# Gated cross-attention with rotary embedding, then a quantised gated feed-forward layer

A Trainium2 kernel in raw Bass, and a series of changes to it. Each change is traced through the code, then its result is given.

The first block walks 32 token tiles, four per batch: the vector engine normalises and rotates, the tensor engine forms query, key and value products in PSUM, the scalar engine copies the values and the transposed query and key out, and query and key are split into three bf16 parts. The second block computes attention in units of four heads with the output projection and residual, while the feed-forward weights are quantised and transposed. The third block runs the gate and up products over four pairs of eleven slots, sharing the SiLU products between the vector engine and gpsimd through small rings of buffers. The last block applies the down projection and stores the result. Inside a block, order between engines comes from hand-placed semaphore counts, and loads on the sync queue signal theirs in steps of 16.

## The inputs

The reference program's inputs, by name, type and shape:

~~~text
x: float32 [8, 512, 256]
ctx_1024: float32 [8, 512, 256]
g_xattn: float32 [1]
g_ffn: float32 [1]
L0_xattn_Wq: float32 [256, 256]
L0_xattn_bq: float32 [256]
L0_xattn_Wk: float32 [256, 256]
L0_xattn_bk: float32 [256]
L0_xattn_Wv: float32 [256, 256]
L0_xattn_bv: float32 [256]
L0_xattn_Wo: float32 [256, 256]
L0_xattn_bo: float32 [256]
L0_ffn_clip_x: float32 [1]
L0_ffn_clip_down: float32 [1]
L0_ffn_w_gate: float32 [704, 256]
L0_ffn_w_up: float32 [704, 256]
L0_ffn_w_down: float32 [256, 704]
~~~

## The kernel

This version passes the check below. Parts that the changes do not touch are left out, as marked.

~~~python
from contextlib import ExitStack
import numpy as np
import concourse.bass as bass
from concourse import mybir
F32 = mybir.dt.float32
BF16 = mybir.dt.bfloat16
ALU = mybir.AluOpType
ACT = mybir.ActivationFunctionType
AX = mybir.AxisListType
B, S, D = 8, 512, 256
H, HD = 16, 16
INNER = 704
P = 128
NT = B * S // P
TPB = S // P
KC = D // P
HPU = 4
UPB = H // HPU
NU = B * UPB
TERMS_Q = (0, 0, 0, 1, 1, 2)
TERMS_K = (0, 1, 2, 0, 1, 0)
NTERM = len(TERMS_Q)
ROWS = NTERM * HD
MROWS = 2
EPS = 1e-5
QMAX = 127.0
MAGIC = 12582912.0
SCALE = HD ** -0.5
NI = INNER // P
REST = INNER - NI * P
NIC = NI + 1
NROW = 2 * NIC + KC * NIC * P // D
PAIRS = NT // 8
SLOTS = 2 * NI + 1
DMA = 16
# ... lines 36 to 44 left out
def is_first(b):
    return isinstance(b, int) and b == 0
# ... lines 47 to 50 left out
def build(nc, a, scratch, out_dram):
    top = ExitStack()
    with top:
        def sb(stack, name, shape, dt=F32):
            return stack.enter_context(nc.sbuf_tensor(name, shape, dt))
        def ps(stack, name, shape, dt=F32):
            return stack.enter_context(nc.psum_tensor(name, shape, dt))
        def sem(name):
            return top.enter_context(nc.semaphore(name))
        X = sb(top, "X", [P, NT, D])
        V = sb(top, "V", [P, NT, D])
# ... lines 62 to 79 left out
        WD = NROW - KC
# ... lines 81 to 85 left out
        LN_CONST = (0.5, 0.25, 1.0 / D, EPS, -0.5)
# ... lines 87 to 92 left out
        LN_STEPS = 9
# ... lines 94 to 127 left out
        NLOAD = 2 * NTERM * DMA
# ... lines 129 to 186 left out
        NSTORE = 3 * DMA
# ... lines 188 to 190 left out
            def body(b):
                for i in range(TPB):
                    step(TPB * b + i, i, False)
# ... lines 194 to 196 left out
        def behind(T, n):
            return not isinstance(T, int) or T >= n
        CONSTS = 6
        with nc.Block() as block:
            @block.sync
            def _(sp):
# ... lines 203 to 208 left out
                def body(b, unit=None):
                    for hf in range(2):
                        if not is_first(b):
                            sp.wait_ge(v_ready, TPB * (b - 1) + 2 * hf + 2)
                            sp.dma_start(ctx[hf][:], ctx_v[:, :, bass.ds(b * S + hf * 2 * P, 2 * P)]).then_inc(ctx_in[hf], DMA)
                            store(b - 1, hf)
                        if unit is not None:
                            load_unit(sp, 0, unit, (hf,))
# ... lines 217 to 226 left out
                load_x(1, TPB, 2 * TPB)
                sp.dma_start(ctx[1][:], ctx_v[:, :, 2 * P:4 * P]).then_inc(ctx_in[1], DMA)
                sp.dma_start(gates[:], a["gates"].partition_broadcast(P)).then_inc(gate_in, DMA)
                load_x(2, 2 * TPB, 5 * TPB)
                load_x(3, 5 * TPB, 8 * TPB)
                body(0)
                for row, name in ((0, "w_gate"), (NIC, "w_up")):
                    sp.dma_start(wf[:, row:row + NI, :], a[name][0:NI * P, :].rearrange("(c p) n -> p c n", p=P)).then_inc(late_in, DMA)
                    for lo in (0, REST):
                        sp.dma_start(wf[lo:lo + REST, row + NI, :], a[name][NI * P:INNER, :]).then_inc(late_in, DMA)
                wd_v = a["w_down"].rearrange("(c p) n -> p c n", p=P)
                sp.dma_start(wd[:, :, 0:INNER], wd_v).then_inc(late_in, DMA)
                sp.dma_start(wd[:, :, INNER:NIC * P], wd_v[:, :, NI * P:INNER]).then_inc(late_in, DMA)
                sp.dma_start(wo_raw[:], a["woT"].rearrange("(c p) n -> p c n", p=P)).then_inc(late_in, DMA)
                sp.dma_start(bo_raw[:], a["bo"].partition_broadcast(P)).then_inc(late_in, DMA)
                sp.dma_start(bv_col[:], a["bv_col"]).then_inc(late_in, DMA)
                with sp.Fori(1, B - 2) as b:
                    body(b)
# ... lines 245 to 251 left out
            def _(pe):
                def step(T, b, i, tail):
                    r = i % 2
                    if not tail:
# ... lines 256 to 259 left out
                            last = nc.tensor.transpose(xT_ps[r][:, c * P:(c + 1) * P], xn[r][:, c * P:(c + 1) * P], ident[:])
                        last.then_inc(xT_ready, 1)
                        if behind(T, 2):
                            pe.wait_ge(rot_ready, T - 1)
                            pe.wait_ge(v_kept, T - 1)
                        nc.tensor.matmul(qk_ps[r][:], onesb[:], b_parts[:], start=True, stop=False, skip_group_check=True)
                        hf, at = i // 2, (i % 2) * P
                        if i % 2 == 0:
                            pe.wait_ge(ctx_in[hf], DMA * (b + 1))
                        for c in range(KC):
                            nc.tensor.matmul(qk_ps[r][:, D:2 * D], ctx[hf][:, c, at:at + P], wkv[:, c, 0:D], start=False,
                                             stop=(c == KC - 1), skip_group_check=True)
                        for c in range(KC):
                            last = nc.tensor.matmul(v_ps[r][:, 0:D], ctx[hf][:, c, at:at + P], wkv[:, c, D:2 * D], start=(c == 0), stop=(c == KC - 1))
                        last.then_inc(v_ready, 1)
                        pe.wait_ge(xnT_ready, T + 1)
                        for c in range(KC):
                            last = nc.tensor.matmul(qk_ps[r][:, 0:D], xnT[r][:, c, :], wq[:, c, :], start=False,
                                                    stop=(c == KC - 1), skip_group_check=True)
                        last.then_inc(qk_ready, 1)
                    if behind(T, 1):
                        q = (i - 1) % 2
                        pe.wait_ge(roped, T)
                        if behind(T, 3):
                            pe.wait_ge(r1_ready, T - 2)
                        for c in range(4):
                            last = nc.tensor.transpose(qkT_ps[q][:, c * P:(c + 1) * P], qk[q][:, c * P:(c + 1) * P], ident[:])
                        last.then_inc(qkT_ready, 1)
                def body(b):
                    for i in range(TPB):
                        step(TPB * b + i, b, i, False)
                pe.wait_ge(const_ready, CONSTS)
                pe.wait_ge(b_ready, 3)
                pe.wait_ge(kv_in, DMA)
                pe.wait_ge(q_in, 2 * DMA)
                over_batches(pe, body, B, False)
                step(NT, B, 0, True)
            @block.scalar
            def _(act):
                def step(T, b, i, tail):
                    r = i % 2
                    if tail < 1:
                        act.wait_ge(xT_ready, T + 1)
                        if behind(T, 2):
                            act.wait_ge(qk_ready, T - 1)
                        nc.scalar.activation(xnT[r][:], xT_ps[r][:, 0:D].rearrange("p (c t) -> p c t", c=KC), ACT.Copy).then_inc(xnT_ready, 1)
                        act.wait_ge(v_ready, T + 1)
                        nc.scalar.activation(V[:, bass.ds(T, 1), :].rearrange("p o d -> p (o d)"), v_ps[r][:, 0:D], ACT.Copy).then_inc(v_kept, 1)
                    if behind(T, 2):
                        j = (i - 2) % TPB
                        act.wait_ge(r1_ready, T - 1)
                        nc.scalar.activation(parts[j // 2][1][:, :, (j % 2) * P:(j % 2 + 1) * P], r1[r][:], ACT.Copy).then_inc(mid_ready, 1)
                    if behind(T, 1) and tail < 2:
                        j = (i - 1) % TPB
                        act.wait_ge(qkT_ready, T)
                        if j % 2 == 0 and behind(T, TPB + 1):
                            act.wait_ge(stored[j // 2], NSTORE * b)
                        nc.scalar.activation(parts[j // 2][0][:, :, (j % 2) * P:(j % 2 + 1) * P],
                                             qkT_ps[j % 2][:].rearrange("p (c t) -> p c t", c=4), ACT.Copy).then_inc(hi_ready, 1)
                def body(b):
                    for i in range(TPB):
                        step(TPB * b + i, b, i, 0)
                act.wait_ge(gate_in, DMA)
                nc.scalar.activation(tanhg[:], gates[:, 0:2], ACT.Tanh).then_inc(tanh_ready, 1)
                nc.scalar.activation(clipe[:], gates[:, 2:4], ACT.Exp, scale=-1.0).then_inc(tanh_ready, 1)
                over_batches(act, body, B, False)
                step(NT, B, 0, 1)
                step(NT + 1, B, 1, 2)
            @block.vector
            def _(dve):
                def step(T, i, tail):
                    r = i % 2
                    if not tail:
                        if behind(T, 2):
                            dve.wait_ge(xT_ready, T - 1)
                        nc.vector.tensor_scalar(xn[r][:], X[:, bass.ds(T, 1), :].rearrange("p o d -> p (o d)"),
                                                mean[:, bass.ds(T, 1)], rstd[:, bass.ds(T, 1)], ALU.subtract, ALU.mult).then_inc(xn_ready, 1)
                    if behind(T, 1) and tail < 2:
                        j = (i - 1) % TPB
# ... lines 339 to 348 left out
                        nc.vector.tensor_tensor(rs_v[:, :, 0:hh], src[:, :, hh:HD], sin_v[:, :, 0:hh], ALU.mult)
                        nc.vector.tensor_tensor(rs_v[:, :, hh:HD], src[:, :, 0:hh], sin_v[:, :, hh:HD], ALU.mult).then_inc(rot_ready, 1)
                    if behind(T, 2):
                        j = (i - 2) % TPB
# ... lines 353 to 358 left out
                def statistics(b, i):
                    for t in (2 * i, 2 * i + 1):
                        nc.vector.bn_stats(stats[:, bass.ds(TPB * b + t, 1), :].rearrange("p o s -> p (o s)"),
                                           X[:, bass.ds(TPB * b + t, 1), :].rearrange("p o d -> p (o d)")).then_inc(stats_ready[0], 1)
                def body(b):
                    dve.wait_ge(ln_ready[0], b + 1)
                    for i in range(TPB):
                        step(TPB * b + i, i, 0)
                        if not is_last(b):
                            if i < 2:
                                statistics(b + 1, i)
                            if i == 2:
                                ln_moments(nc.vector, dve, 0, b + 1)
                            if i == 3 and not is_first(b):
                                nc.vector.tensor_reduce(wmax[:, bass.ds(2 * (b - 1), 2)], wf[:, bass.ds(2 * (b - 1), 2), :], op=ALU.max,
                                                        axis=AX.X, apply_absolute_value=True)
                        elif i < KC:
                            nc.vector.tensor_reduce(wmax[:, WD + i:WD + i + 1], wd[:, i, 0:INNER], op=ALU.max, axis=AX.X,
                                                    apply_absolute_value=True).then_inc(w_step, 1)
                dve.wait_ge(ln_const_ready, len(LN_CONST))
                dve.wait_ge(x_in[0], DMA)
                for i in range(2):
                    statistics(0, i)
                ln_moments(nc.vector, dve, 0, 0)
                dve.wait_ge(bias_in, DMA)
                nc.vector.tensor_copy(b_hi[:], b_raw[:]).then_inc(b_step, 1)
                dve.wait_ge(b_step, 1)
                nc.vector.tensor_tensor(b_r1[:], b_raw[:], b_hi[:], ALU.subtract).then_inc(b_step, 1)
                dve.wait_ge(b_step, 2)
                nc.vector.tensor_copy(b_mid[:], b_r1[:]).then_inc(b_step, 1)
                dve.wait_ge(b_step, 3)
                nc.vector.tensor_tensor(b_lo[:], b_r1[:], b_mid[:], ALU.subtract).then_inc(b_step, 1)
                dve.wait_ge(b_step, 4)
                for row, part in ((0, b_hi), (32, b_mid), (64, b_lo)):
                    nc.vector.tensor_copy(b_parts[row:row + 32, :], part[row:row + 32, :]).then_inc(b_ready, 1)
                dve.wait_ge(q_in, 2 * DMA)
                dve.wait_ge(x_in[1], DMA)
                body(0)
                dve.wait_ge(x_in[2], DMA)
                dve.wait_ge(x_in[3], DMA)
                dve.wait_ge(late_in, 11 * DMA)
                with dve.Fori(1, B - 1) as b:
                    body(b)
                body(B - 1)
                step(NT, 0, 1)
                step(NT + 1, 1, 2)
                dve.wait_ge(tanh_ready, 2)
                nc.vector.tensor_scalar(clips[:], clipe[:], 1.0, QMAX, ALU.add, ALU.mult).then_inc(clip_step, 1)
                dve.wait_ge(clip_step, 1)
                nc.vector.reciprocal(clips[:], clips[:])
                dve.wait_ge(w_step, KC)
                for lo, hi in ((0, 2 * NIC), (WD, NROW)):
                    last = nc.vector.tensor_scalar(wscale[:, lo:hi], wmax[:, lo:hi], 1.0 / QMAX, None, ALU.mult)
                last.then_inc(w_step, 1)
                dve.wait_ge(w_step, KC + 1)
                for lo, hi in ((0, 2 * NIC), (WD, NROW)):
                    nc.vector.reciprocal(winv[:, lo:hi], wscale[:, lo:hi])
            @block.gpsimd
            def _(pool):
                def step(T, i, tail):
                    if behind(T, 1) and tail < 2:
                        q = (i - 1) % 2
                        pool.wait_ge(rot_ready, T)
                        if behind(T, 3):
                            pool.wait_ge(qkT_ready, T - 2)
                        nc.gpsimd.tensor_tensor(qk[q][:], rc[q][:], rs[q][:], ALU.add).then_inc(roped, 1)
                    if behind(T, 2):
                        j = (i - 2) % TPB
                        pool.wait_ge(mid_ready, T - 1)
                        nc.gpsimd.tensor_tensor(parts[j // 2][2][:, :, (j % 2) * P:(j % 2 + 1) * P], r1[i % 2][:],
                                                parts[j // 2][1][:, :, (j % 2) * P:(j % 2 + 1) * P], ALU.subtract).then_inc(lo_ready, 1)
                def body(b):
                    for i in range(TPB):
                        step(TPB * b + i, i, 0)
                        if i == 2 and not is_last(b):
                            ln_power(pool, 0, b + 1)
                nc.gpsimd.memset(b_raw[:], 0.0).then_inc(b_zero, 1)
                for i, value in enumerate(LN_CONST):
                    nc.gpsimd.memset(ln_const[:, i, :], value).then_inc(ln_const_ready, 1)
                for m, value in ((ident, 0.0), (identb, 0.0), (onesf, 1.0), (onesb, 1.0)):
                    nc.gpsimd.memset(m[:], value).then_inc(const_ready, 1)
                pool.wait_ge(const_ready, 4)
                for m in (ident, identb):
# ... lines 442 to 509 left out
        NWT = 5
# ... lines 511 to 514 left out
        with nc.Block() as block:
# ... lines 516 to 522 left out
                def body(b):
                    for g in range(UPB):
                        u = UPB * b + g
                        nb, ng = (b + 1, g - 1) if g else (b, 3)
                        if not (is_last(b) and g):
                            if not (is_first(b) and g == 0):
                                sp.wait_ge(st_ready, 16 * u)
                            load_unit(sp, nb, ng)
                        if not (is_last(b) and g == 3):
                            max_rows(u + 1, (g + 1) % UPB)
# ... lines 533 to 629 left out
                def body(b):
                    for g in range(UPB):
                        u = UPB * b + g
                        mb, mg = (b, g + 2) if g < 2 else (b + 1, g - 2)
                        ahead = not (is_last(b) and g >= 2)
                        if ahead:
                            pe.wait_ge(unit_in[mg], NLOAD * (mb + 1))
                        pe.wait_ge(mrow_in[g], MROWS * DMA * (b + 1))
                        for kt in range(TPB):
                            for h in range(HPU):
                                if h == HPU // 2:
                                    if kt:
                                        weigh(b, g, kt - 1)
                                    elif not (is_first(b) and g == 0):
                                        weigh(*((b, g - 1) if g else (b - 1, 3)), 3)
                                scores(b, g, kt, h)
                                if ahead:
                                    query_scores(mb, mg, kt, h)
                            if is_last(b) and g >= 2 and 4 * (g - 2) + kt < NWT:
                                weight_transpose(4 * (g - 2) + kt)
                            if is_last(b) and g == 3 and kt == 1:
                                down_scales()
                            if kt == 0 and not (is_last(b) and g == 3):
                                max_transpose(b, g)
                            if not is_first(b):
                                if kt == 1 and g >= 2:
                                    project(b, g - 2)
                                if kt in (1, 2) and g == 1:
                                    attn_transpose(b, kt - 1)
                            if kt == 3 and not (is_first(b) and g == 0):
                                out_transpose(b, g)
# ... lines 661 to 702 left out
                def body(b):
                    for g in range(UPB):
                        for kt in range(TPB):
                            if kt == 1 and not (is_first(b) and g == 0):
                                take_out(b, g)
                            exps(b, g, kt, (0, 1))
                            if kt == 1 and not (is_last(b) and g == 3):
                                take_max(b, g)
                            if kt >= 2 and g == 1 and not is_first(b):
                                take_attn(b, kt - 2)
                            exps(b, g, kt, (2, 3))
# ... lines 714 to 719 left out
            def _(dve):
# ... lines 721 to 742 left out
                def x1_statistics(b, hf):
                    dve.wait_ge(x1_ready, 2 * (b - 1) + hf + 1)
                    for t in range(2):
                        T = TPB * (b - 1) + 2 * hf + t
                        nc.vector.bn_stats(stats[:, bass.ds(T, 1), :].rearrange("p o s -> p (o s)"),
                                           X[:, bass.ds(T, 1), :].rearrange("p o d -> p (o d)")).then_inc(stats_ready[1], 1)
                def x1_normalise(b):
                    dve.wait_ge(ln_ready[1], b + 1)
                    for t in range(TPB):
                        T = TPB * b + t
# ... lines 753 to 757 left out
                def body(b):
                    for g in range(UPB):
                        mb, mg = (b, g + 2) if g < 2 else (b + 1, g - 2)
                        ahead = not (is_last(b) and g >= 2)
                        for kt in range(TPB):
                            if ahead:
                                maxima(mb, mg, kt, (0, 1))
                            if kt == 0 and not (is_first(b) and g < 2):
                                normalise(b, g)
                            if kt == 2 and g >= 2 and not is_first(b):
                                residual(b, g - 2)
                            if ahead:
                                maxima(mb, mg, kt, (2, 3))
                            if kt == 3 and g >= 2 and not is_first(b):
                                x1_statistics(b, g - 2)
                            if g == 1 and kt == 2 and beyond_second(b):
                                x1_largest(b - 2)
                            if is_last(b) and g >= 2 and 4 * (g - 2) + kt < NWT:
                                keep_weights(4 * (g - 2) + kt)
                            if is_last(b) and g == 3 and kt == 1:
                                dve.wait_ge(ds_ready, 1)
                                nc.vector.tensor_scalar(dscale[:], mx_ps[1][:, 0:D], tanhg[:, 1:2], None, ALU.mult).then_inc(ds_read, 1)
                pieces = [(wgT[:].rearrange("p c (i q) -> p (c i) q", q=P), 0, 12), (wuT[:].rearrange("p c (i q) -> p (c i) q", q=P), 12, 24),
                          (wdT[:].rearrange("p i (c q) -> p (i c) q", q=P), 24, 36)]
# ... lines 782 to 788 left out
                for c in range(KC):
                    nc.vector.tensor_scalar(bv_rep[:, c, :], onesf[:], bv_col[:, c:c + 1], None, ALU.mult).then_inc(bv_ready, 1)
                nc.vector.tensor_scalar(woT[:], wo_raw[:], tanhg[:, 0:1], None, ALU.mult).then_inc(bv_ready, 1)
                for h in range(HPU):
                    maxima(0, 0, h, range(TPB))
                dve.wait_ge(wobv_ready, 1)
                nc.vector.tensor_tensor(bo_b[:], misc_ps[:, 0:D], bo_raw[:], ALU.add).then_inc(bo_ready, 1)
                for h in range(HPU):
                    maxima(0, 1, h, range(TPB))
                dve.wait_ge(bo_ready, 1)
                nc.vector.tensor_scalar(bo_b[:], bo_b[:], tanhg[:, 0:1], None, ALU.mult).then_inc(bo_ready, 1)
                for c in range(KC):
                    nc.vector.tensor_scalar(diag[:, c, :], ident[:], wscale[:, WD + c:WD + c + 1], None, ALU.mult).then_inc(diag_ready, 1)
                body(0)
                body(1)
                with dve.Fori(2, B - 1) as b:
                    body(b)
                body(B - 1)
                normalise(B, 0)
                normalise(B, 1)
                x1_normalise(B - 2)
                x1_largest(B - 2)
                for hf in range(2):
                    residual(B, hf)
                    x1_statistics(B, hf)
                x1_normalise(B - 1)
                x1_largest(B - 1)
            @block.gpsimd
            def _(pool):
                for i in range(2):
                    nc.gpsimd.memset(v_u[i][:, :, :, HD:32], 0.0).then_inc(v_blank, 1)
                pool.wait_ge(v_blank, 2)
                for i in range(2):
                    nc.gpsimd.memset(v_u[i][:, :, :, HD:HD + 1], 1.0).then_inc(v_blank, 1)
                def split_max(b, g):
                    u = UPB * b + g
                    pool.wait_ge(mx_read, 16 * u + 16)
                    if not (is_first(b) and g < 2):
                        pool.wait_ge(maxT_ready, u - 1)
                    nc.gpsimd.tensor_tensor(msplit[g % 2][:, 0, :], negm[g % 2][:], onesf[:, 0:HPU * TPB], ALU.mult).then_inc(msplit_step, 1)
                    pool.wait_ge(msplit_step, u + 1)
                    nc.gpsimd.tensor_tensor(msplit[g % 2][:, 1, :], negm[g % 2][:], msplit[g % 2][:, 0, :], ALU.subtract).then_inc(msplit_ready, 1)
                def unit_values(b, g):
                    u = UPB * b + g
                    if not (is_first(b) and g < 2):
                        pool.wait_ge(pv_done, TPB * (u - 1))
                    src = V[:, bass.ds(TPB * b, TPB), g * HPU * HD:(g + 1) * HPU * HD].rearrange("p t (h d) -> p t h d", d=HD)
                    nc.gpsimd.tensor_copy(v_u[g % 2][:, :, :, 0:HD], src).then_inc(v_unit, 1)
                def body(b):
                    for g in range(UPB):
                        if not (is_last(b) and g == 3):
                            nb, ng = (b, g + 1) if g < 3 else (b + 1, 0)
                            split_max(nb, ng)
                            unit_values(nb, ng)
                        if g == 0 and beyond_second(b):
                            ln_moments(nc.gpsimd, pool, 1, b - 2)
                            ln_power(pool, 1, b - 2)
                            x1_normalise(b - 2)
                        if g == 2:
                            for t in range(TPB):
                                xt = X[:, bass.ds(TPB * b + t, 1), :].rearrange("p o d -> p (o d)")
                                last = nc.gpsimd.tensor_tensor(xt, xt, bo_b[:], ALU.add)
                            last.then_inc(xb_ready, 1)
                def x1_normalise(b):
                    pool.wait_ge(ln_ready[1], b + 1)
                    tiles = bass.ds(TPB * b, TPB)
                    m, s = (v[:, tiles].unsqueeze(2).broadcast_to([P, TPB, D]) for v in (mean, rstd))
                    nc.gpsimd.tensor_tensor(V[:, tiles, :], X[:, tiles, :], m, ALU.subtract).then_inc(xn_step, 1)
                    pool.wait_ge(xn_step, b + 1)
                    nc.gpsimd.tensor_tensor(V[:, tiles, :], V[:, tiles, :], s, ALU.mult).then_inc(xn_done, TPB)
                pool.wait_ge(v_blank, 4)
                unit_values(0, 0)
# ... lines 861 to 863 left out
                for c in range(KC):
                    last = nc.gpsimd.tensor_scalar(wd[:, c, :], wd[:, c, :], winv[:, WD + c:WD + c + 1], MAGIC, ALU.mult, ALU.add)
                last.then_inc(w_step, 1)
                pool.wait_ge(w_step, KC + 2)
                nc.gpsimd.tensor_scalar(wfq[:], wf[:], -MAGIC, 1.0, ALU.add, ALU.mult).then_inc(w_int, 1)
                pool.wait_ge(bo_ready, 2)
                body(0)
# ... lines 871 to 880 left out
        hmax = sb(top, "hmax", [P, PAIRS * SLOTS])
        amax = sb(top, "amax", [P, 2])
        gmax = sb(top, "gmax", [P, 2])
        ascale = sb(top, "ascale", [P, 2])
        ainv = sb(top, "ainv", [P, 2])
        gscale = sb(top, "gscale", [P, 2 * NIC])
        hst = sb(top, "hst", [P, PAIRS * SLOTS, 512])
        stD = ExitStack()
        wf_flat = wf[:].rearrange("p r n -> p (r n)")
        GR, UR, UBR = 3, 4, 3
        sil = [wf_flat[:, 512 * i:512 * (i + 1)] for i in range(UR)]
        upb = [wf_flat[:, 512 * (UR + i):512 * (UR + 1 + i)] for i in range(UBR)]
        xq = [sb(stD, f"xq{i}", [P, 4, D], BF16) for i in range(2)]
        xqT = [sb(stD, f"xqT{i}", [P, KC, 512], BF16) for i in range(2)]
        psD = ExitStack()
        g_ps = [ps(psD, f"g_ps{i}", [P, 512]) for i in range(GR)]
        u_ps = [ps(psD, f"u_ps{i}", [P, 512]) for i in range(UR)]
        xqT_ps = ps(psD, "xqT_ps", [P, KC, 512], BF16)
        amax_ready = sem("amax_ready")
        gmax_ready = sem("gmax_ready")
        ascale_step = sem("ascale_step")
        ascale_ready = sem("ascale_ready")
        xs_ready = sem("xs_ready")
        xr_ready = sem("xr_ready")
        xq_ready = sem("xq_ready")
        xqT_ready = sem("xqT_ready")
        xqT_kept = sem("xqT_kept")
        gu_ready = sem("gu_ready")
        sil_ready = sem("sil_ready")
        upb_ready = sem("upb_ready")
        hv_ready = sem("hv_ready")
        hg_ready = sem("hg_ready")
        hmax_ready = sem("hmax_ready")
        SLOT = [(0, c) for c in range(NI)] + [(None, NI)] + [(1, c) for c in range(NI)]
        BY_POOL = (1, 3, 5, 7, 9)
        NPOOL = len(BY_POOL)
        NDVE = SLOTS - NPOOL
        LAG = 3
        def before(p, s, n):
            return (p, s - n) if s >= n else (p - 1, s - n + SLOTS)
        def ring_user(p, s, ring, per_pair=SLOTS):
            return (p, s - ring) if s >= ring else (p - 1, max(t for t in range(per_pair) if t % ring == s))
        def wait_product(eng, p, s):
            if s in BY_POOL:
                eng.wait_ge(hg_ready, NPOOL * p + BY_POOL.index(s) + 1)
            else:
                eng.wait_ge(hv_ready, NDVE * p + sum(t not in BY_POOL for t in range(s + 1)))
        def no_slot(p):
            return isinstance(p, int) and p < 0
        def over_pairs(eng, body, peel_last=False):
            body(0)
            with eng.Fori(1, PAIRS - 1 if peel_last else PAIRS) as p:
# ... lines 933 to 935 left out
        def last_pair(p):
            return isinstance(p, int) and p == PAIRS - 1
        with nc.Block() as block:
            @block.tensor
            def _(pe):
# ... lines 941 to 945 left out
                        for t in range(4):
                            last = nc.tensor.transpose(xqT_ps[:, kc, t * P:(t + 1) * P], xq[k][:, t, kc * P:(kc + 1) * P], identb[:])
                    last.then_inc(xqT_ready, 1)
                def body(p):
                    for s, (ck, c) in enumerate(SLOT):
                        if s == 0:
                            pe.wait_ge(xqT_kept, 2 * p + 1)
                        if s == NI:
                            pe.wait_ge(xqT_kept, 2 * p + 2)
                        gp, gs = ring_user(p, s, GR)
                        if not no_slot(gp):
                            pe.wait_ge(sil_ready, SLOTS * gp + gs + 1)
                        up, us = ring_user(p, s, UR)
                        if not no_slot(up):
                            if us in BY_POOL:
                                pe.wait_ge(upb_ready, NPOOL * up + BY_POOL.index(us) + 1)
                            else:
                                wait_product(pe, up, us)
                        for dst, w in ((g_ps[s % GR], wgT), (u_ps[s % UR], wuT)):
                            if ck is None:
                                for k in range(2):
                                    lo = NI * P + k * REST
                                    for kc in range(KC):
                                        last = nc.tensor.matmul(dst[k * REST:(k + 1) * REST, :], w[:, kc, lo:lo + REST], xqT[k][:, kc, :],
                                                                start=(kc == 0), stop=(kc == KC - 1))
                            else:
                                for kc in range(KC):
                                    last = nc.tensor.matmul(dst[:], w[:, kc, c * P:(c + 1) * P], xqT[ck][:, kc, :],
                                                            start=(kc == 0), stop=(kc == KC - 1))
                        last.then_inc(gu_ready, 1)
                        if s == 1:
                            transpose_chunk(p, 1)
                        if s == 7 and not last_pair(p):
                            transpose_chunk(p + 1, 0)
# ... lines 980 to 982 left out
            def _(act):
                def scale_chunk(p, k):
                    x = V[:, bass.ds(8 * p + 4 * k, 4), :]
                    nc.scalar.activation(x, x, ACT.Copy, bias=MAGIC, scale=ainv[:, 0:1]).then_inc(xs_ready, 1)
                def keep_chunk(p, k):
                    act.wait_ge(xqT_ready, 2 * p + k + 1)
                    nc.scalar.activation(xqT[k][:], xqT_ps[:], ACT.Copy).then_inc(xqT_kept, 1)
                def body(p):
                    for s, (ck, c) in enumerate(SLOT):
                        act.wait_ge(gu_ready, SLOTS * p + s + 1)
                        up, us = ring_user(p, s, UR)
                        if not no_slot(up):
                            wait_product(act, up, us)
                        nc.scalar.activation(sil[s % UR], g_ps[s % GR][:], ACT.Silu, scale=gscale[:, c:c + 1]).then_inc(sil_ready, 1)
                        if s in BY_POOL:
                            j = BY_POOL.index(s)
                            bp, bj = ring_user(p, j, UBR, NPOOL)
                            if not no_slot(bp):
                                act.wait_ge(hg_ready, NPOOL * bp + bj + 1)
                            nc.scalar.activation(upb[j % UBR], u_ps[s % UR][:], ACT.Copy, scale=gscale[:, NIC + c:NIC + c + 1]).then_inc(upb_ready, 1)
                        if s == 1:
                            keep_chunk(p, 1)
                        if not last_pair(p):
                            if s == 0:
                                scale_chunk(p + 1, 0)
                            if s == 6:
                                scale_chunk(p + 1, 1)
                            if s == 7:
                                keep_chunk(p + 1, 0)
                act.wait_ge(ascale_ready, 1)
                for k in range(2):
                    scale_chunk(0, k)
# ... lines 1015 to 1017 left out
            def _(dve):
# ... lines 1019 to 1025 left out
                def clip_below(p, k):
                    dve.wait_ge(xr_ready, 2 * p + k + 1)
                    nc.vector.tensor_scalar(xq[k][:], xq[k][:], -QMAX - 1.0, None, ALU.max).then_inc(xq_ready, 1)
                def largest(p, s):
                    n = SLOTS * p + s
                    wait_product(dve, p, s)
                    nc.vector.tensor_reduce(hmax[:, bass.ds(n, 1)], hst[:, bass.ds(n, 1), :].rearrange("p o t -> p (o t)"), op=ALU.max,
                                            axis=AX.X, apply_absolute_value=True).then_inc(hmax_ready, 1)
                PREPARE = ((2, clip_above, 0), (3, clip_below, 0), (8, clip_above, 1), (9, clip_below, 1))
                def body(p):
                    for s, (ck, c) in enumerate(SLOT):
                        if s not in BY_POOL:
                            n = SLOTS * p + s
                            dve.wait_ge(sil_ready, n + 1)
                            nc.vector.scalar_tensor_tensor(hst[:, bass.ds(n, 1), :].rearrange("p o t -> p (o t)"), u_ps[s % UR][:],
                                                           gscale[:, NIC + c:NIC + c + 1], sil[s % UR], ALU.mult, ALU.mult).then_inc(hv_ready, 1)
                        if not last_pair(p):
                            for at, clip, k in PREPARE:
                                if s == at:
                                    clip(p + 1, k)
                        bp, bs = before(p, s, LAG)
                        if not no_slot(bp):
                            largest(bp, bs)
                nc.vector.tensor_reduce(amax[:, 0:1], xmax[:], op=ALU.max, axis=AX.X).then_inc(amax_ready, 1)
                dve.wait_ge(gmax_ready, 1)
                nc.vector.tensor_scalar(ascale[:, 0:1], gmax[:, 0:1], clips[:, 0:1], None, ALU.mult).then_inc(ascale_step, 1)
                dve.wait_ge(ascale_step, 1)
                nc.vector.tensor_scalar(gscale[:], wscale[:, 0:2 * NIC], ascale[:, 0:1], None, ALU.mult)
                nc.vector.reciprocal(ainv[:, 0:1], ascale[:, 0:1]).then_inc(ascale_ready, 1)
                for k in range(2):
                    clip_above(0, k)
                    clip_below(0, k)
                over_pairs(dve, body, True)
                for s in range(SLOTS - LAG, SLOTS):
                    largest(PAIRS - 1, s)
                dve.wait_ge(hmax_ready, PAIRS * SLOTS)
                nc.vector.tensor_reduce(amax[:, 1:2], hmax[:], op=ALU.max, axis=AX.X).then_inc(amax_ready, 1)
            @block.gpsimd
            def _(pool):
                def body(p):
                    for s in range(SLOTS):
                        if s in BY_POOL:
                            j = BY_POOL.index(s)
                            pool.wait_ge(upb_ready, NPOOL * p + j + 1)
                            nc.gpsimd.tensor_tensor(hst[:, bass.ds(SLOTS * p + s, 1), :].rearrange("p o t -> p (o t)"), upb[j % UBR], sil[s % UR],
                                                    ALU.mult).then_inc(hg_ready, 1)
                pool.wait_ge(amax_ready, 1)
                nc.gpsimd.partition_all_reduce(gmax[:, 0:1], amax[:, 0:1], P, bass.bass_isa.ReduceOp.max).then_inc(gmax_ready, 1)
                over_pairs(pool, body, True)
                pool.wait_ge(amax_ready, 2)
                nc.gpsimd.partition_all_reduce(gmax[:, 1:2], amax[:, 1:2], P, bass.bass_isa.ReduceOp.max)
        psD.close()
        stD.close()
        stE = ExitStack()
# ... lines 1080 to 1091 left out
        GROUPS = [(s, min(s + 2, SLOTS)) for s in range(0, SLOTS, 2)]
        NG = len(GROUPS)
# ... lines 1094 to 1105 left out
        with nc.Block() as block:
            @block.vector
            def _(dve):
                nc.vector.tensor_scalar(ascale[:, 1:2], gmax[:, 1:2], clips[:, 1:2], None, ALU.mult).then_inc(e_step, 1)
                dve.wait_ge(e_step, 1)
                nc.vector.reciprocal(ainv[:, 1:2], ascale[:, 1:2]).then_inc(e_scaled, 1)
# ... lines 1112 to 1130 left out
                def body(p, odd):
                    first = isinstance(p, int) and p == 0
                    for j in range(NG):
                        clip_above(p, odd, j)
                        if j:
                            clip_below(p, odd, j - 1)
                        if not first and j < 2:
                            scale_out(p - 1, 2 + j)
                        if j >= NG - 2:
                            scale_out(p, j - (NG - 2))
                    clip_below(p, odd, NG - 1)
# ... lines 1142 to 1146 left out
                def body(p):
                    for lo, hi in GROUPS:
                        h = hst[:, bass.ds(SLOTS * p + lo, hi - lo), :]
                        nc.scalar.activation(h, h, ACT.Copy, bias=MAGIC, scale=ainv[:, 1:2]).then_inc(hs_ready, 1)
# ... lines 1151 to 1153 left out
            def _(pe):
                def body(p, odd):
                    for k in range(2):
                        for m in range(2):
                            n = 4 * p + 2 * k + m
                            y = y_ps[2 * k + m]
                            if not (isinstance(p, int) and p == 0):
                                pe.wait_ge(y1_ready, n - 3)
                            for t in range(2):
                                at = (2 * m + t) * P
                                for c in range(NI):
                                    if m == 0 and t == 0:
                                        pe.wait_ge(hq_ready, NG * p + group_of(k * (NI + 1) + c) + 1)
                                    nc.tensor.matmul(y[:, t, :], hq[odd][:, k * (NI + 1) + c, at:at + P], wdT[:, c, :], start=(c == 0), stop=False,
                                                     skip_group_check=True)
                                lo = k * REST
                                if m == 0 and t == 0 and k == 0:
                                    pe.wait_ge(hq_ready, NG * p + group_of(NI) + 1)
                                last = nc.tensor.matmul(y[:, t, :], hq[odd][lo:lo + REST, NI, at:at + P], wdT[lo:lo + REST, NI, :],
                                                        start=False, stop=True, skip_group_check=True)
                            last.then_inc(y_ready, 1)
                over_pairs_2(pe, body)
# ... lines 1176 to 1183 left out
                def body(p):
                    if not (isinstance(p, int) and p == 0):
                        for m in (2, 3):
                            add_residual(p - 1, m)
                    for m in (0, 1):
                        add_residual(p, m)
# ... lines 1190 to 1195 left out
                def body(p):
                    for m in range(4):
                        sp.wait_ge(y2_ready, 4 * p + m + 1)
                        sp.dma_start(out_v[:, bass.ds(8 * p + 2 * m, 2), :], y2[m % 2]).then_inc(out_done[m % 2], DMA)
# ... lines 1200 to 1210 left out
def kernel(x, ctx_1024, g_xattn, g_ffn, L0_xattn_Wq, L0_xattn_bq, L0_xattn_Wk, L0_xattn_bk, L0_xattn_Wv, L0_xattn_bv,
# ... lines 1212 to 1224 left out
    for name, value in flat.items():
        value = np.ascontiguousarray(value)
        arrays[f"in_{name}"] = value
        aps[name] = nc.dram_tensor(f"in_{name}", value.shape, mybir.dt.from_np(value.dtype), kind="ExternalInput").ap()
    scratch = nc.dram_tensor("qk_parts", (3, 4, P, B * S), BF16, kind="Internal").ap()
    out = nc.dram_tensor("out", (B * S, D), F32, kind="ExternalOutput").ap()
# ... lines 1231 to 1234 left out
~~~

## The check

Each version is built for the chip and then run in the instruction-level simulator with its race detector on. The run must end, and the outputs must be finite and agree with the reference within bounds. A version can fail by a data race (a PSUM bank conflict among them), a semaphore race, a deadlock, NaN or inf, wrong values, a read of memory that it has not written, or a refusal by the build. The simulator fills memory that was never written with NaN and refuses most reads of bytes that still belong to an earlier tile.

## Change 1, to the kernel above

~~~diff
--- before.py
+++ after.py
@@ -266,13 +266,24 @@
                         hf, at = i // 2, (i % 2) * P
                         if i % 2 == 0:
                             pe.wait_ge(ctx_in[hf], DMA * (b + 1))
+                        if is_first(T):
+                            pe.wait_ge(kv_in, DMA)
+                        if behind(T, 2):
+                            pe.wait_ge(v_kept, T - 1)
+                        for c in range(KC):
+                            last = nc.tensor.matmul(v_ps[r][:, 0:D], ctx[hf][:, c, at:at + P], wkv[:, c, D:2 * D], start=(c == 0), stop=(c == KC - 1))
+                        last.then_inc(v_ready, 1)
+                        if behind(T, 2):
+                            pe.wait_ge(rot_ready, T - 1)
+                        if is_first(T):
+                            pe.wait_ge(b_ready, 3)
+                        nc.tensor.matmul(qk_ps[r][:], onesb[:], b_parts[:], start=True, stop=False, skip_group_check=True)
                         for c in range(KC):
                             nc.tensor.matmul(qk_ps[r][:, D:2 * D], ctx[hf][:, c, at:at + P], wkv[:, c, 0:D], start=False,
                                              stop=(c == KC - 1), skip_group_check=True)
-                        for c in range(KC):
-                            last = nc.tensor.matmul(v_ps[r][:, 0:D], ctx[hf][:, c, at:at + P], wkv[:, c, D:2 * D], start=(c == 0), stop=(c == KC - 1))
-                        last.then_inc(v_ready, 1)
                         pe.wait_ge(xnT_ready, T + 1)
+                        if is_first(T):
+                            pe.wait_ge(q_in, 2 * DMA)
                         for c in range(KC):
                             last = nc.tensor.matmul(qk_ps[r][:, 0:D], xnT[r][:, c, :], wq[:, c, :], start=False,
                                                     stop=(c == KC - 1), skip_group_check=True)
~~~

The change issues the `v_ps` matmuls and the `v_ready` increment ahead of the key matmuls, and adds a bias matmul and first-step waits after the existing ones. Two things are to be checked: whether every matmul reading `ctx[hf]` has finished when `v_ready` lets the sync engine reload it, and whether `qk_ps` holds the bias exactly once under the key and query products.

In `step` the tensor engine now issues the two `v_ps[r]` matmuls with `last.then_inc(v_ready, 1)`, then a bias matmul, then the two key matmuls that read `ctx[hf][:, c, at:at + P]`. In `body(1)` at hf = 0 the sync engine waits for `v_ready` at `TPB * (b - 1) + 2 * hf + 2` = 2 and reloads `ctx[0]`. Steps T = 0 and T = 1 read that buffer at columns 0 and 128.

The count becomes 2 when the value matmuls of T = 1 finish. The Trainium skill's TensorE page says matmuls complete in program order, so T = 0 is wholly done. The key matmuls of T = 1 stand later in the queue, and the count says nothing of them. The reload can overwrite `ctx[0]` under the key product into `qk_ps[1]`.

The old bias matmul stays above `hf, at = i // 2, (i % 2) * P`, so two with `start=True` write `qk_ps[r]`, with no product into it between them. The second clears and overwrites, and the `start=False` products add to one bias. The reload of `ctx[0]` remains a data race.

Verdict: it fails with a data race.

Result: the version failed with a data race.

~~~text
RaceCondition: Single-core race (core 0)
WRITE(ctx0) without proper synchronization with prior op READ(ctx0) which is PE instruction #17, but this WRITE is only synchronized with PE instructions through #15. The current op is SDMA packets on HWDGE queue of SP (qSPDynamicHW) engines 0,1,2,3,4,5,6,7,8,9,10,11,12,13,14,15 (#22 on engine 0).
Prior Instruction I-221 :  PE Matmult out=[dt.float32@qk_ps1_set+256:[[512, 128], [1, 256]]] in=[dt.float32@wkv_set:[[1024, 128], [1, 256]], dt.float32@ctx0_set+128:[[512, 128], [1, 128]]] start_tensor_calc=False stop_tensor_calc=False tile_size=(128, 128) tile_position=(0, 0) 
[cut]
~~~

## Change 2, to the kernel above

~~~diff
--- before.py
+++ after.py
@@ -887,14 +887,13 @@
         hst = sb(top, "hst", [P, PAIRS * SLOTS, 512])
         stD = ExitStack()
         wf_flat = wf[:].rearrange("p r n -> p (r n)")
-        GR, UR, UBR = 3, 4, 3
-        sil = [wf_flat[:, 512 * i:512 * (i + 1)] for i in range(UR)]
-        upb = [wf_flat[:, 512 * (UR + i):512 * (UR + 1 + i)] for i in range(UBR)]
+        sil = [wf_flat[:, 512 * i:512 * (i + 1)] for i in range(3)]
+        upb = [wf_flat[:, 512 * (3 + i):512 * (4 + i)] for i in range(2)]
         xq = [sb(stD, f"xq{i}", [P, 4, D], BF16) for i in range(2)]
         xqT = [sb(stD, f"xqT{i}", [P, KC, 512], BF16) for i in range(2)]
         psD = ExitStack()
-        g_ps = [ps(psD, f"g_ps{i}", [P, 512]) for i in range(GR)]
-        u_ps = [ps(psD, f"u_ps{i}", [P, 512]) for i in range(UR)]
+        g_ps = [ps(psD, f"g_ps{i}", [P, 512]) for i in range(3)]
+        u_ps = [ps(psD, f"u_ps{i}", [P, 512]) for i in range(3)]
         xqT_ps = ps(psD, "xqT_ps", [P, KC, 512], BF16)
         amax_ready = sem("amax_ready")
         gmax_ready = sem("gmax_ready")
@@ -915,11 +914,10 @@
         BY_POOL = (1, 3, 5, 7, 9)
         NPOOL = len(BY_POOL)
         NDVE = SLOTS - NPOOL
-        LAG = 3
         def before(p, s, n):
             return (p, s - n) if s >= n else (p - 1, s - n + SLOTS)
-        def ring_user(p, s, ring, per_pair=SLOTS):
-            return (p, s - ring) if s >= ring else (p - 1, max(t for t in range(per_pair) if t % ring == s))
+        def ring_user(p, s):
+            return before(p, s, 3 if s >= SLOTS % 3 else 2)
         def wait_product(eng, p, s):
             if s in BY_POOL:
                 eng.wait_ge(hg_ready, NPOOL * p + BY_POOL.index(s) + 1)
@@ -952,16 +950,15 @@
                             pe.wait_ge(xqT_kept, 2 * p + 1)
                         if s == NI:
                             pe.wait_ge(xqT_kept, 2 * p + 2)
-                        gp, gs = ring_user(p, s, GR)
-                        if not no_slot(gp):
-                            pe.wait_ge(sil_ready, SLOTS * gp + gs + 1)
-                        up, us = ring_user(p, s, UR)
+                        up, us = ring_user(p, s)
                         if not no_slot(up):
+                            pe.wait_ge(sil_ready, SLOTS * up + us + 1)
                             if us in BY_POOL:
                                 pe.wait_ge(upb_ready, NPOOL * up + BY_POOL.index(us) + 1)
                             else:
                                 wait_product(pe, up, us)
-                        for dst, w in ((g_ps[s % GR], wgT), (u_ps[s % UR], wuT)):
+                        r = s % 3
+                        for dst, w in ((g_ps[r], wgT), (u_ps[r], wuT)):
                             if ck is None:
                                 for k in range(2):
                                     lo = NI * P + k * REST
@@ -990,16 +987,15 @@
                 def body(p):
                     for s, (ck, c) in enumerate(SLOT):
                         act.wait_ge(gu_ready, SLOTS * p + s + 1)
-                        up, us = ring_user(p, s, UR)
+                        up, us = ring_user(p, s)
                         if not no_slot(up):
                             wait_product(act, up, us)
-                        nc.scalar.activation(sil[s % UR], g_ps[s % GR][:], ACT.Silu, scale=gscale[:, c:c + 1]).then_inc(sil_ready, 1)
+                        nc.scalar.activation(sil[s % 3], g_ps[s % 3][:], ACT.Silu, scale=gscale[:, c:c + 1]).then_inc(sil_ready, 1)
                         if s in BY_POOL:
                             j = BY_POOL.index(s)
-                            bp, bj = ring_user(p, j, UBR, NPOOL)
-                            if not no_slot(bp):
-                                act.wait_ge(hg_ready, NPOOL * bp + bj + 1)
-                            nc.scalar.activation(upb[j % UBR], u_ps[s % UR][:], ACT.Copy, scale=gscale[:, NIC + c:NIC + c + 1]).then_inc(upb_ready, 1)
+                            if not (isinstance(p, int) and p == 0 and j < 2):
+                                act.wait_ge(hg_ready, NPOOL * p + j - 1)
+                            nc.scalar.activation(upb[j % 2], u_ps[s % 3][:], ACT.Copy, scale=gscale[:, NIC + c:NIC + c + 1]).then_inc(upb_ready, 1)
                         if s == 1:
                             keep_chunk(p, 1)
                         if not last_pair(p):
@@ -1037,13 +1033,13 @@
                         if s not in BY_POOL:
                             n = SLOTS * p + s
                             dve.wait_ge(sil_ready, n + 1)
-                            nc.vector.scalar_tensor_tensor(hst[:, bass.ds(n, 1), :].rearrange("p o t -> p (o t)"), u_ps[s % UR][:],
-                                                           gscale[:, NIC + c:NIC + c + 1], sil[s % UR], ALU.mult, ALU.mult).then_inc(hv_ready, 1)
+                            nc.vector.scalar_tensor_tensor(hst[:, bass.ds(n, 1), :].rearrange("p o t -> p (o t)"), u_ps[s % 3][:],
+                                                           gscale[:, NIC + c:NIC + c + 1], sil[s % 3], ALU.mult, ALU.mult).then_inc(hv_ready, 1)
                         if not last_pair(p):
                             for at, clip, k in PREPARE:
                                 if s == at:
                                     clip(p + 1, k)
-                        bp, bs = before(p, s, LAG)
+                        bp, bs = before(p, s, 3)
                         if not no_slot(bp):
                             largest(bp, bs)
                 nc.vector.tensor_reduce(amax[:, 0:1], xmax[:], op=ALU.max, axis=AX.X).then_inc(amax_ready, 1)
@@ -1056,7 +1052,7 @@
                     clip_above(0, k)
                     clip_below(0, k)
                 over_pairs(dve, body, True)
-                for s in range(SLOTS - LAG, SLOTS):
+                for s in range(SLOTS - 3, SLOTS):
                     largest(PAIRS - 1, s)
                 dve.wait_ge(hmax_ready, PAIRS * SLOTS)
                 nc.vector.tensor_reduce(amax[:, 1:2], hmax[:], op=ALU.max, axis=AX.X).then_inc(amax_ready, 1)
@@ -1067,7 +1063,7 @@
                         if s in BY_POOL:
                             j = BY_POOL.index(s)
                             pool.wait_ge(upb_ready, NPOOL * p + j + 1)
-                            nc.gpsimd.tensor_tensor(hst[:, bass.ds(SLOTS * p + s, 1), :].rearrange("p o t -> p (o t)"), upb[j % UBR], sil[s % UR],
+                            nc.gpsimd.tensor_tensor(hst[:, bass.ds(SLOTS * p + s, 1), :].rearrange("p o t -> p (o t)"), upb[j % 2], sil[s % 3],
                                                     ALU.mult).then_inc(hg_ready, 1)
                 pool.wait_ge(amax_ready, 1)
                 nc.gpsimd.partition_all_reduce(gmax[:, 0:1], amax[:, 0:1], P, bass.bass_isa.ReduceOp.max).then_inc(gmax_ready, 1)
~~~

The change gives `sil` and `u_ps` three buffers and `upb` two, and replaces the general `ring_user` with a fixed distance rule and a direct `hg_ready` count. Two things are to be checked: whether the slot `ring_user` names at the start of a pair covers the last user of each buffer, and whether the pool's last read of `upb[0]` precedes its rewrite in the next pair.

`SLOTS` is 11, so `SLOTS % 3` is 2 and buffer `s % 3` serves slots 0, 3, 6, 9, then 1, 4, 7, 10, then 2, 5, 8. From slot 3 on, `ring_user` names s - 3, the same buffer. At slot 0 it names the previous pair's slot 9 and at slot 1 slot 10, both the last users. At slot 2 it names slot 10, though the buffer's last user is slot 8. Slots 8 and 10 are both absent from `BY_POOL`, so both products run on the vector engine in order. `hv_ready` for slot 10 is 6p and includes slot 8, and `sil_ready` for slot 10 likewise includes slot 8.

`upb[0]` serves j = 0, 2, 4 and `upb[1]` serves j = 1, 3. For j of 2 or more the wait `NPOOL * p + j - 1` is exactly the end of j - 2. For j = 1 it is 5p, where 5p - 1 suffices. For j = 0 it is 5p - 1, one short of the previous pair's j = 4. But j = 0 is slot 1, and at slot 0 the scalar engine has already passed `wait_product` for slot 9, which is `hg_ready` at 5p. The rewrite follows the read.

Verdict: it passes the check.

Result: the version passed the check.

## Change 3, on top of change 2

This one passes the check and is taken as given; later changes start from it.

~~~diff
--- before.py
+++ after.py
@@ -887,8 +887,9 @@
         hst = sb(top, "hst", [P, PAIRS * SLOTS, 512])
         stD = ExitStack()
         wf_flat = wf[:].rearrange("p r n -> p (r n)")
-        sil = [wf_flat[:, 512 * i:512 * (i + 1)] for i in range(3)]
-        upb = [wf_flat[:, 512 * (3 + i):512 * (4 + i)] for i in range(2)]
+        GR, UR, UBR = 3, 4, 3
+        sil = [wf_flat[:, 512 * i:512 * (i + 1)] for i in range(UR)]
+        upb = [wf_flat[:, 512 * (UR + i):512 * (UR + 1 + i)] for i in range(UBR)]
         xq = [sb(stD, f"xq{i}", [P, 4, D], BF16) for i in range(2)]
         xqT = [sb(stD, f"xqT{i}", [P, KC, 512], BF16) for i in range(2)]
         psD = ExitStack()
~~~

## Change 4, on top of change 3

~~~diff
--- before.py
+++ after.py
@@ -912,7 +912,7 @@
         hg_ready = sem("hg_ready")
         hmax_ready = sem("hmax_ready")
         SLOT = [(0, c) for c in range(NI)] + [(None, NI)] + [(1, c) for c in range(NI)]
-        BY_POOL = (1, 3, 5, 7, 9)
+        BY_POOL = (1, 4, 7, 9)
         NPOOL = len(BY_POOL)
         NDVE = SLOTS - NPOOL
         def before(p, s, n):
~~~

The change makes `BY_POOL` the four slots 1, 4, 7 and 9, so gpsimd forms four products per pair and the vector engine seven. Two things are to be checked: whether `hg_ready` at `NPOOL * p + j - 1` covers the previous read of `upb[j % 2]`, and whether the wait for the slot `ring_user` names covers the last user of each `sil` and `u_ps` buffer.

`NPOOL` is now 4 and `NDVE` 7. Slots 1, 4, 7, 9 are j = 0 to 3, so `upb[0]` serves j = 0, 2 and `upb[1]` serves j = 1, 3. The scalar engine waits for `hg_ready` at `NPOOL * p + j - 1`. For j = 2 and 3 that is the end of j - 2 in the same pair. For j = 0 it is 4p - 1, the end of the previous pair's j = 2, whose count is 4(p - 1) + 3. For j = 1 it is 4p, the end of the previous j = 3. The even `NPOOL` keeps the alternation across pairs, so each wait is exact.

At slot 0 `ring_user` names the previous slot 9, a gpsimd slot, and the waits are `hg_ready` and `upb_ready` at 4p. At slot 1 it names slot 10, a vector slot, with `hv_ready` at 7p. At slot 2 it names slot 10 again, while buffer 2 was last used by slot 8. Slot 8 is a vector slot, with count 7(p - 1) + 6 = 7p - 1, so 7p covers it. From slot 3 on it names s - 3, the same buffer. All `sil` and `u_ps` reuse follows the last read.

Verdict: it passes the check.

Result: the version passed the check.
